# A change to a kernel

A Trainium2 kernel in Tile for eight cores. Each change is traced through the code before it is run; then its result is given, and at the end why.

## The inputs

From the reference program:

~~~python
kernel_name = 'mk_decoder_preln_d1_seqx_r4_030a76'
~~~

The reference program's inputs, by name, type and shape, before any split over the cores:

~~~text
x: bfloat16 [8, 256, 256]
ctx_1024: bfloat16 [8, 77, 256]
L0_attn_Wq: bfloat16 [256, 256]
L0_attn_Wk: bfloat16 [256, 256]
L0_attn_Wv: bfloat16 [256, 256]
L0_attn_Wo: bfloat16 [256, 256]
L0_xattn_Wq: bfloat16 [256, 256]
L0_xattn_bq: bfloat16 [256]
L0_xattn_Wk: bfloat16 [256, 256]
L0_xattn_bk: bfloat16 [256]
L0_xattn_Wv: bfloat16 [256, 256]
L0_xattn_bv: bfloat16 [256]
L0_xattn_Wo: bfloat16 [256, 256]
L0_xattn_bo: bfloat16 [256]
L0_ffn_w1: bfloat16 [1024, 256]
L0_ffn_conv_w: bfloat16 [1024, 1, 3]
L0_ffn_conv_b: bfloat16 [1024]
L0_ffn_w2: bfloat16 [256, 1024]
~~~

## The kernel

This version passes the check below. Lines that stand in the diff are not repeated here, as marked.

~~~python
import concourse.bass as bass
import concourse.tile as tile
from concourse import mybir
from concourse.kernels.custom_comms.mesh import tile_mesh_allgather_device
ALU = mybir.AluOpType
ACT = mybir.ActivationFunctionType
AX = mybir.AxisListType
BF = mybir.dt.bfloat16
FH = mybir.dt.float16
F32 = mybir.dt.float32
P = 128
H = 16
MAGIC = 12582912.0
def input_shard_spec():
    b = (("core_a", "core_b", "hbm"), None, None)
    return {"x": b, "ctx_1024": b, "L0_ffn_w1": b[:2], "L0_ffn_w2": (None, b[0]), "L0_ffn_conv_w": b}
def kernel(tc, ins, outs):
    nc = tc.nc
    out = outs[0]
    V, S, G, T = nc.vector, nc.scalar, nc.gpsimd, nc.tensor
    GROUPS = [list(range(8))]
    with (
        tc.sbuf_pool(name="sb", bufs=1) as sb,
        tc.sbuf_pool(name="wk", bufs=2) as wk,
        tc.psum_pool(name="px", bufs=2) as px,
        tc.psum_pool(name="pu", bufs=2) as pu,
        tc.psum_pool(name="pm", bufs=2) as pm,
        tc.manual_schedule(engines={mybir.EngineType.PE, mybir.EngineType.Activation, mybir.EngineType.DVE}),
    ):
        def pmt(shape, dt=F32):
            return pm.tile(shape, dt, name="m")
        xs = sb.tile([P, 2, 256], BF, name="xs")
        nc.sync.dma_start(out=xs[:], in_=ins["x"][0].rearrange("(t p) d -> p t d", p=P))
        wn = sb.tile([P, 3, 2, 256], BF, name="wn")
        for i, nm in enumerate(["L0_attn_Wq", "L0_attn_Wk", "L0_attn_Wv"]):
            nc.sync.dma_start(out=wn[:, i], in_=ins[nm].rearrange("(t p) d -> p t d", p=P))
        w1s = sb.tile([P, 256], BF, name="w1s")
        nc.sync.dma_start(out=w1s[:], in_=ins["L0_ffn_w1"][:, :])
        w2s = sb.tile([P, 2, P], BF, name="w2s")
        nc.sync.dma_start(out=w2s[:], in_=ins["L0_ffn_w2"].rearrange("(t p) j -> p t j", p=P))
        ctx = sb.tile([P, 256], BF, name="ctx")
        nc.sync.dma_start(out=ctx[0:77, :], in_=ins["ctx_1024"][0])
        won = sb.tile([P, 2, 256], BF, name="won")
        nc.sync.dma_start(out=won[:], in_=ins["L0_attn_Wo"].rearrange("(t p) d -> p t d", p=P))
        xw = {}
        for nm in ["Wk", "Wv", "Wq"]:
            xw[nm] = sb.tile([P, 2, 256], BF, name="x" + nm)
            nc.sync.dma_start(out=xw[nm][:], in_=ins["L0_xattn_" + nm].rearrange("(t p) d -> p t d", p=P))
        xb = sb.tile([1, 4, 256], BF, name="xb")
        for i, nm in enumerate(["bq", "bk", "bv", "bo"]):
            nc.sync.dma_start(out=xb[:, i], in_=ins["L0_xattn_" + nm].rearrange("(a d) -> a d", a=1))
        wop = sb.tile([P, 8, 256], BF, name="wop")
        for j in range(4):
            nc.sync.dma_start(out=wop[32 * j:32 * j + 32], in_=ins["L0_xattn_Wo"].rearrange("(l r) d -> r l d", r=32))
        eps = sb.tile([P, 1], F32, name="eps")
        V.memset(eps[:], 1e-5)
        idb = sb.tile([P, P], BF, name="idb")
        V.memset(idb[:], 0.0)
        G.affine_select(out=idb[:], in_=idb[:], compare_op=ALU.not_equal, fill=1.0, base=0,
                        pattern=[[-1, P]], channel_multiplier=1)
        cw = sb.tile([P, 3], BF, name="cw")
        nc.gpsimd.dma_start(out=cw[:], in_=ins["L0_ffn_conv_w"].rearrange("p a k -> p (a k)"))
        cb = sb.tile([1, 1024], BF, name="cb")
        nc.gpsimd.dma_start(out=cb[:], in_=ins["L0_ffn_conv_b"].rearrange("(a d) -> a d", a=1))
        junk = sb.tile([P, 1], F32, name="junk")
        S.activation(out=junk[:], in_=eps[:], func=ACT.Sqrt)
# ... lines 67 to 75 stand in the diff
        V.memset(F[:], 0.0)
        sgn2 = sb.tile([P, 2, H], F32, name="sgn2")
        V.memset(sgn2[:, 0], 2.0)
        V.memset(sgn2[:, 1], -2.0)
        G.memset(F[:, :, 0, :, 17:19], 1.0)
        G.memset(F[:, :, 1, :, 18:19], 1.0)
        onesr = sb.tile([1, 256], BF, name="onesr")
        V.memset(onesr[:], 1.0)
        nhalf = sb.tile([P, 1], F32, name="nhalf")
# ... lines 85 to 90 stand in the diff
        G.memset(onesf[:], 1.0)
        vn = sb.tile([P, 2, H, 17], BF, name="vn")
        G.memset(vn[:, :, :, 16:17], 1.0)
        wkp = sb.tile([P, 2, H, 32], BF, name="wkp")
        G.memset(wkp[:], 0.0)
        bqp = sb.tile([1, 2, H, 32], BF, name="bqp")
        G.memset(bqp[:], 0.0)
        v2 = sb.tile([P, H, 17], BF, name="v2")
        G.memset(v2[:, :, 16:17], 1.0)
        wqp = sb.tile([P, 2, H, 32], BF, name="wqp")
        xqT = sb.tile([P, 2, 258], FH, name="xqT")
        for c in (0, 257):
            G.memset(xqT[:, :, c:c + 1], 0.0)
        msk = sb.tile([P, 4, 4, 17], BF, name="msk")
        G.memset(msk[:], 0.0)
        for j in range(4):
            G.memset(msk[32 * j:32 * j + 32, :, j, :], -1.0)
# ... lines 108 to 126 stand in the diff
            V.tensor_scalar(out=xh[:, t], in0=xs[:, t], scalar1=mva[:, t, 0:1], scalar2=rsa[:, t:t + 1],
                            op0=ALU.subtract, op1=ALU.mult)
        def transpose_rows(src, ident):
            ps = pmt([P, 2, 256], src.dtype)
            for t in range(2):
                for b in range(2):
                    T.transpose(out=ps[:, b, t * P:(t + 1) * P], in_=src[:, t, b * P:(b + 1) * P], identity=ident[:])
            return ps
        wT = sb.tile([P, 2, 768], BF, name="wT")
        def weight_T(i):
            ps = pmt([P, 2, 256], BF)
            for dt in range(2):
                for ot in range(2):
                    T.transpose(out=ps[:, dt, ot * P:ot * P + P], in_=wn[:, i, ot, dt * P:(dt + 1) * P], identity=idb[:])
            S.copy(out=wT[:, :, i * 256:(i + 1) * 256], in_=ps[:])
        weight_T(0)
        weight_T(1)
        xT = sb.tile([P, 2, 256], BF, name="xT")
        ps = transpose_rows(xh, idb)
        V.tensor_copy(out=xT[:], in_=ps[:])
        pa = sb.tile([P, 2], F32, name="pa")
        V.tensor_reduce(out=pa[:, 0:1], in_=w1s[:], axis=AX.X, op=ALU.add, apply_absolute_value=True)
        V.tensor_reduce(out=pa[:, 1:2], in_=w2s[:].rearrange("p t j -> p (t j)"), axis=AX.X, op=ALU.add,
                        apply_absolute_value=True)
        pall = sb.tile([P, 8, 2], F32, name="pall")
        tile_mesh_allgather_device(tc, pall[:], pa[:], "R p f -> S p R f", replica_groups=GROUPS)
        weight_T(2)
        woT = sb.tile([P, 2, 256], BF, name="woT")
        ps = pmt([P, 2, 256], BF)
        for dt in range(2):
            for ot in range(2):
                T.transpose(out=ps[:, dt, ot * P:ot * P + P], in_=won[:, ot, dt * P:(dt + 1) * P], identity=idb[:])
        S.copy(out=woT[:], in_=ps[:])
        for dt in range(2):
            G.tensor_copy(out=wkp[:, dt, :, 0:16], in_=xw["Wk"][:, dt].rearrange("p (h e) -> p h e", e=16))
        G.tensor_copy(out=bqp[:, :, :, 0:16], in_=xb[:, 0:2].rearrange("p a (h e) -> p a h e", e=16))
        G.tensor_tensor(out=dg[:], in0=idb[:].unsqueeze(1).to_broadcast([P, 3, P]),
                        in1=cw[:].unsqueeze(2).to_broadcast([P, 3, P]), op=ALU.mult)
        G.memset(wqp[:], 0.0)
        for dt in range(2):
            G.tensor_copy(out=wqp[:, dt, :, 0:16], in_=xw["Wq"][:, dt].rearrange("p (h e) -> p h e", e=16))
        nrm = sb.tile([P, 2, 2 * H], F32, name="nrm")
        am1 = sb.tile([P, 2, 2 * H], F32, name="am1")
        r = sb.tile([P, 2, 2, H], F32, name="r")
        qk_ps = pu.tile([P, 2, 512], F32, name="u")
        for t in range(2):
            for dt in range(2):
                T.matmul(qk_ps[:, t], lhsT=xT[:, dt, t * P:(t + 1) * P], rhs=wT[:, dt, 0:512], start=dt == 0, stop=dt == 1)
        sqs = []
        for t in range(2):
            sq = wk.tile([P, 512], F32, name="sq")
            S.activation(out=sq[:], in_=qk_ps[:, t], func=ACT.Square)
            sqs.append(sq)
# ... lines 180 to 224 stand in the diff
            for a in range(2):
                for gi in range(2):
                    T.transpose(out=FTp[g2][:, a, 0, gi * 256 + t * P:gi * 256 + (t + 1) * P],
                                in_=F[:, t, a, 8 * g2 + 4 * gi:8 * g2 + 4 * gi + 4, :].rearrange("p h e -> p (h e)"),
                                identity=idh[:])
        def feature_evac(g2):
            V.tensor_copy(out=FT[0][:, 2 * g2:2 * g2 + 2], in_=FTp[g2][:, 0, 0].rearrange("p (g n) -> p g n", g=2))
            S.copy(out=FT[1][:, 2 * g2:2 * g2 + 2], in_=FTp[g2][:, 1, 0].rearrange("p (g n) -> p g n", g=2))
        feature_T(0, 0)
        feature_T(0, 1)
        feature_evac(0)
        feature_T(1, 0)
        feature_T(1, 1)
        feature_evac(1)
        def u_mm(pr):
            gi, jj = pr // 2, pr % 2
            u = pu.tile([P, 2, 2, 256], F32, name="u")
            for j2 in range(2):
                j = 2 * jj + j2
                for mt in range(2):
                    T.matmul(u[:, j2, mt], lhsT=FT[1][32 * j:32 * j + 18, gi, mt * P:(mt + 1) * P],
                             rhs=FT[0][32 * j:32 * j + 18, gi, :], start=True, stop=True, skip_group_check=True)
            return u
        us = {0: u_mm(0)}
        kvp = pmt([P, 4, 68])
        for gi in range(4):
            for t in range(2):
                T.matmul(kvp[:, gi], lhsT=F[:, t, 1, 4 * gi:4 * gi + 4, :].rearrange("p h e -> p (h e)"),
# ... lines 253 to 299 stand in the diff
        def first(pr):
            uf = us[pr][:].rearrange("p a b n -> p (a b n)")
            xx = wk.tile([P, 1024], FH, name="xx", bufs=4)
            xxs[pr] = xx
            if KINDS[pr] == "D":
                sq1 = wk.tile([P, 1024], F32, name="sq1")
                S.activation(out=sq1[:], in_=uf, func=ACT.Square, bias=1.0)
                return sq1
            up = wk.tile([P, 1024], FH, name="up")
            up2 = wk.tile([P, 1024], FH, name="up2")
            V.tensor_scalar(out=up[:], in0=uf, scalar1=0.0, scalar2=None, op0=ALU.max)
            V.tensor_scalar(out=up2[:], in0=up[:], scalar1=2.0, scalar2=None, op0=ALU.add)
            eng = G if KINDS[pr] == "P" else V
            eng.tensor_tensor(out=xx[:], in0=up2[:], in1=up[:], op=ALU.mult)
            return None
        def clamp(pr, sq1):
            V.tensor_scalar(out=xxs[pr][:], in0=sq1[:], scalar1=-1.0, scalar2=0.0, op0=ALU.add, op1=ALU.max)
        def root(pr):
            z = wk.tile([P, 2, 2, 256], FH, name="z", bufs=3)
            S.activation(out=z[:].rearrange("p a b n -> p (a b n)"), in_=xxs[pr][:], func=ACT.Sqrt)
            zs[pr] = z
        def accum(pr):
            gi, jj = pr // 2, pr % 2
            for j2 in range(2):
                h = 4 * gi + 2 * jj + j2
                for nt in range(2):
                    for mt in range(2):
                        T.matmul(acc[nt][:, h * 17:(h + 1) * 17], lhsT=zs[pr][:, j2, mt, nt * P:(nt + 1) * P],
# ... lines 328 to 337 stand in the diff
        accum(0)
        clamp(2, s2)
# ... lines 340 to 345 stand in the diff
        root(2)
        accum(2)
        root(3)
        clamp(5, s5)
        us[7] = u_mm(7)
        accum(3)
        first(6)
        root(5)
        accum(5)
        first(7)
        root(4)
        accum(4)
        root(6)
# ... lines 359 to 383 stand in the diff
        x1h = sb.tile([P, 2, 256], BF, name="x1h")
        for t in range(2):
            V.tensor_scalar(out=x1h[:, t], in0=xres[t][:], scalar1=mvb[:, t, 0:1], scalar2=rsb[:, t:t + 1],
                            op0=ALU.subtract, op1=ALU.mult)
        x1T = sb.tile([P, 2, 256], BF, name="x1T")
        ps = transpose_rows(x1h, idb)
        for dt in range(2):
            V.tensor_copy(out=x1T[:, dt].rearrange("p (t l b) -> p t l b", b=16, t=2),
                          in_=ps[:, dt].rearrange("p (b l t) -> p t l b", b=16, t=2))
        q2T = sb.tile([P, 4, 256], BF, name="q2T")
        for gp in range(2):
            ps = pmt([P, 2, 256])
            for g2 in range(2):
                gi = 2 * gp + g2
                for dt in range(2):
                    T.matmul(ps[:, g2], lhsT=wqp[:, dt, 4 * gi:4 * gi + 4, :].rearrange("p h e -> p (h e)"),
                             rhs=x1T[:, dt], start=dt == 0, stop=dt == 1)
# ... lines 401 to 430 stand in the diff
        ps = pmt([P, 4, P], BF)
        for h4 in range(4):
            T.transpose(out=ps[:, h4], in_=a2[:, h4].rearrange("p j t e -> p (j t e)"), identity=idb[:])
        V.tensor_copy(out=a2T[:].rearrange("p l h b -> p h l b"), in_=ps[:].rearrange("p h (l b) -> p h l b", b=16))
        for t in range(2):
            T.matmul(xres[t][:], lhsT=onesr[:, 0:P], rhs=xb[:, 3], start=False, stop=False, skip_group_check=True)
        for l in range(8):
# ... lines 438 to 449 stand in the diff
        V.reciprocal(out=sc[:], in_=am[:])
        ve = sb.tile([P, 2], F32, name="ve")
# ... lines 452 to 512 stand in the diff
~~~

## The check

Each version is built for the chip and then run in the instruction-level simulator with its race detector on. The run must end, and the outputs must be finite and agree with the reference within bounds. A version can fail by a data race, a semaphore race, a deadlock, NaN or inf, wrong values, a read of memory that it has not written, or a refusal by the build. The simulator fills memory that was never written with NaN and refuses most reads of bytes that still belong to an earlier tile. Tile gives a tile its slot at its first write; tiles of one tag take their slots in the order in which the code first writes them, while other ready work may be reordered; a deadlock over slots is found when the kernel is built.

## Change 1, to the kernel above

~~~diff
--- before.py
+++ after.py
@@ -67,9 +67,9 @@
         dz = sb.tile([P, 512], BF, name="dz")
         V.memset(dz[:], 0.0)
         def warm(n):
-            d = pu.tile([P, 1024], F32, name="u")
+            d = pmt([P, 512])
             for i in range(n):
-                T.matmul(d[:, 512 * (i % 2):512 * (i % 2) + 512], lhsT=dz[:, 0:P], rhs=dz[:], start=True, stop=True,
+                T.matmul(d[:], lhsT=dz[:, 0:P], rhs=dz[:], start=True, stop=True,
                          skip_group_check=True)
         warm(7)
         F = sb.tile([P, 2, 2, H, 32], FH, name="F")
@@ -85,6 +85,11 @@
         V.memset(nhalf[:], -0.5)
         off = sb.tile([P, 1], F32, name="off")
         V.memset(off[:], -1536.0)
+        poff = sb.tile([P, 1], F32, name="poff")
+        V.memset(poff[:], 1536.0)
+        pm1 = sb.tile([P, 2], F32, name="pm1")
+        V.memset(pm1[:, 0:1], 1.0)
+        V.memset(pm1[:, 1:2], -1.0)
         idh = sb.tile([P, P], FH, name="idh")
         G.tensor_copy(out=idh[:], in_=idb[:])
         onesf = sb.tile([P, P], F32, name="onesf")
@@ -108,19 +113,21 @@
         kv0 = sb.tile([P, 272], BF, name="kv0")
         G.memset(kv0[:], 0.0)
         dg = sb.tile([P, 3, P], BF, name="dg")
-        def stats(src, mv, t):
-            st = wk.tile([P, 6], F32, name="st")
-            V.bn_stats(out=st[:], in_=src)
-            V.bn_aggr(out=mv[:, t], in_=st[:])
+        def stats(src, nm):
+            mv = sb.tile([P, 2, 2], F32, name="mv" + nm)
+            st = sb.tile([P, 2, 6], F32, name="st" + nm)
+            for t in range(2):
+                V.bn_stats(out=st[:, t], in_=src[t])
+            for t in range(2):
+                V.bn_aggr(out=mv[:, t], in_=st[:, t])
+            return mv
         def inv_std(mv, nm):
             sd = sb.tile([P, 2], F32, name="sd" + nm)
             S.activation(out=sd[:], in_=mv[:, :, 1], func=ACT.Sqrt, bias=eps[:])
             rs = sb.tile([P, 2], F32, name="rs" + nm)
             V.reciprocal(out=rs[:], in_=sd[:])
             return rs
-        mva = sb.tile([P, 2, 2], F32, name="mva")
-        for t in range(2):
-            stats(xs[:, t], mva, t)
+        mva = stats([xs[:, 0], xs[:, 1]], "a")
         rsa = inv_std(mva, "a")
         xh = sb.tile([P, 2, 256], BF, name="xh")
         for t in range(2):
@@ -180,45 +187,69 @@
         FTp = [pu.tile([P, 2, 2, 512], FH, name="u")]
         for t in range(2):
             V.tensor_reduce(out=nrm[:, t], in_=sqs[t][:].rearrange("p (h e) -> p h e", e=16), axis=AX.X, op=ALU.add)
-            V.tensor_scalar(out=am1[:, t], in0=nrm[:, t], scalar1=-1.0, scalar2=None, op0=ALU.add)
-            V.reciprocal(out=r[:, t].rearrange("p a h -> p (a h)"), in_=am1[:, t])
-            g = wk.tile([P, 2, H], F32, name="g")
-            V.tensor_tensor(out=g[:], in0=r[:, t], in1=sgn2[:], op=ALU.mult)
-            S.activation(out=F[:, t, 0, :, 16], in_=r[:, t, 0], func=ACT.Copy, scale=2.0)
-            S.activation(out=F[:, t, 1, :, 16], in_=r[:, t, 1], func=ACT.Copy, scale=2.0, bias=1.0)
-            S.activation(out=F[:, t, 1, :, 17], in_=r[:, t, 1], func=ACT.Copy, scale=2.0)
+        V.tensor_scalar(out=am1[:], in0=nrm[:], scalar1=-1.0, scalar2=None, op0=ALU.add)
+        V.reciprocal(out=r[:].rearrange("p t a h -> p t (a h)"), in_=am1[:])
+        g = sb.tile([P, 2, 2, H], F32, name="g")
+        V.tensor_tensor(out=g[:], in0=r[:], in1=sgn2[:].unsqueeze(1).to_broadcast([P, 2, 2, H]), op=ALU.mult)
+        for t in range(2):
             V.tensor_tensor(out=F[:, t, :, :, 0:16],
                             in0=qk_ps[:, t].rearrange("p (a h e) -> p a h e", a=2, e=16),
-                            in1=g[:].unsqueeze(3).to_broadcast([P, 2, H, 16]), op=ALU.mult)
+                            in1=g[:, t].unsqueeze(3).to_broadcast([P, 2, H, 16]), op=ALU.mult)
+        ctxT = sb.tile([P, 2, 77], BF, name="ctxT")
+        ps = pmt([P, 2, 78], BF)
+        for dt in range(2):
+            T.transpose(out=ps[:, dt, 0:77], in_=ctx[0:77, dt * P:(dt + 1) * P], identity=idb[0:77, 0:77])
+        S.copy(out=ctxT[:], in_=ps[:, :, 0:77])
+        ps = pmt([P, 2, 4])
+        for a in range(2):
+            for gi in range(4):
+                T.matmul(ps[:, a, gi:gi + 1], lhsT=bqp[:, a, 4 * gi:4 * gi + 4, :].rearrange("p h e -> p (h e)"),
+                         rhs=onesr[:, 0:1], start=True, stop=True, skip_group_check=True)
+        bcol = sb.tile([P, 2, 4], F32, name="bcol")
+        S.copy(out=bcol[:], in_=ps[:])
+        k2T = sb.tile([P, 4, 77], BF, name="k2T")
+        ps = pmt([P, 4, 77])
+        for gi in range(4):
+            for dt in range(2):
+                T.matmul(ps[:, gi], lhsT=wkp[:, dt, 4 * gi:4 * gi + 4, :].rearrange("p h e -> p (h e)"),
+                         rhs=ctxT[:, dt], start=dt == 0, stop=dt == 1)
+        for gi in range(4):
+            S.activation(out=k2T[:, gi], in_=ps[:, gi], func=ACT.Identity, bias=bcol[:, 1, gi:gi + 1])
+        ps = pmt([P, 256])
+        for dt in range(2):
+            T.matmul(ps[0:77], lhsT=ctxT[:, dt], rhs=xw["Wv"][:, dt], start=dt == 0, stop=False)
+        T.matmul(ps[0:77], lhsT=onesr[:, 0:77], rhs=xb[:, 2], start=False, stop=True)
+        S.copy(out=v2[0:77, :, 0:16], in_=ps[0:77].rearrange("p (h e) -> p h e", e=16))
+        for t in range(2):
             ps = pmt([P, 256])
             for dt in range(2):
                 T.matmul(ps[:], lhsT=xT[:, dt, t * P:(t + 1) * P], rhs=wT[:, dt, 512:768], start=dt == 0, stop=dt == 1)
             S.copy(out=vn[:, t, :, 0:16], in_=ps[:].rearrange("p (h e) -> p h e", e=16))
-            if t == 0:
-                ctxT = sb.tile([P, 2, 77], BF, name="ctxT")
-                ps = pmt([P, 2, 78], BF)
-                for dt in range(2):
-                    T.transpose(out=ps[:, dt, 0:77], in_=ctx[0:77, dt * P:(dt + 1) * P], identity=idb[0:77, 0:77])
-                S.copy(out=ctxT[:], in_=ps[:, :, 0:77])
-                ps = pmt([P, 2, 4])
-                for a in range(2):
-                    for gi in range(4):
-                        T.matmul(ps[:, a, gi:gi + 1], lhsT=bqp[:, a, 4 * gi:4 * gi + 4, :].rearrange("p h e -> p (h e)"),
-                                 rhs=onesr[:, 0:1], start=True, stop=True, skip_group_check=True)
-                bcol = sb.tile([P, 2, 4], F32, name="bcol")
-                V.tensor_copy(out=bcol[:], in_=ps[:])
-                k2T = sb.tile([P, 4, 77], BF, name="k2T")
-                ps = pmt([P, 4, 77])
-                for gi in range(4):
-                    for dt in range(2):
-                        T.matmul(ps[:, gi], lhsT=wkp[:, dt, 4 * gi:4 * gi + 4, :].rearrange("p h e -> p (h e)"),
-                                 rhs=ctxT[:, dt], start=dt == 0, stop=dt == 1)
-                V.tensor_tensor(out=k2T[:], in0=ps[:], in1=bcol[:, 1].unsqueeze(2).to_broadcast([P, 4, 77]), op=ALU.add)
-                ps = pmt([P, 256])
-                for dt in range(2):
-                    T.matmul(ps[0:77], lhsT=ctxT[:, dt], rhs=xw["Wv"][:, dt], start=dt == 0, stop=False)
-                T.matmul(ps[0:77], lhsT=onesr[:, 0:77], rhs=xb[:, 2], start=False, stop=True)
-                S.copy(out=v2[0:77, :, 0:16], in_=ps[0:77].rearrange("p (h e) -> p h e", e=16))
+        S.activation(out=F[:, :, 0, :, 16], in_=r[:, :, 0], func=ACT.Copy, scale=2.0)
+        S.activation(out=F[:, :, 1, :, 16], in_=r[:, :, 1], func=ACT.Copy, scale=2.0, bias=1.0)
+        S.activation(out=F[:, :, 1, :, 17], in_=r[:, :, 1], func=ACT.Copy, scale=2.0)
+        psw = pmt([P, 8, 2])
+        T.matmul(psw[:], lhsT=onesf[:], rhs=pall[:], start=True, stop=True)
+        ws = sb.tile([P, 2], F32, name="ws")
+        V.tensor_reduce(out=ws[:], in_=psw[:].rearrange("p r a -> p a r"), axis=AX.X, op=ALU.add)
+        thr = sb.tile([P, 2, 2], F32, name="thr")
+        V.tensor_scalar(out=thr[:, 0], in0=ws[:], scalar1=0.5 / 262144.0, scalar2=0.5e-5, op0=ALU.mult, op1=ALU.max)
+        V.tensor_scalar(out=thr[:, 1], in0=ws[:], scalar1=-0.5 / 262144.0, scalar2=-0.5e-5, op0=ALU.mult, op1=ALU.min)
+        mw = sb.tile([P, 2], F32, name="mw")
+        V.tensor_scalar(out=mw[:], in0=ws[:], scalar1=1.0 / 262144.0, scalar2=1e-5, op0=ALU.mult, op1=ALU.max)
+        mwn = sb.tile([P, 2], F32, name="mwn")
+        G.tensor_tensor(out=mwn[:], in0=mw[:, 0:1].to_broadcast([P, 2]), in1=pm1[:], op=ALU.mult)
+        warm(5)
+        def ternary(w, a, nm):
+            hi = sb.tile([P, 256], BF, name="hi" + nm)
+            G.tensor_tensor(out=hi[:], in0=w, in1=thr[:, 0, a:a + 1].to_broadcast([P, 256]), op=ALU.is_gt)
+            lo = sb.tile([P, 256], BF, name="lo" + nm)
+            G.tensor_tensor(out=lo[:], in0=w, in1=thr[:, 1, a:a + 1].to_broadcast([P, 256]), op=ALU.is_lt)
+            q = sb.tile([P, 256], BF, name="q" + nm)
+            G.tensor_tensor(out=q[:], in0=hi[:], in1=lo[:], op=ALU.subtract)
+            return q
+        q1 = ternary(w1s[:], 0, "1")
+        q2 = ternary(w2s[:].rearrange("p t j -> p (t j)"), 1, "2")
         FTp.append(pu.tile([P, 2, 2, 512], FH, name="u"))
         FT = [sb.tile([P, 4, 256], FH, name=f"FT{a}") for a in range(2)]
         def feature_T(g2, t):
@@ -253,47 +284,6 @@
                          rhs=vn[:, t, 4 * gi:4 * gi + 4, :].rearrange("p h e -> p (h e)"),
                          start=t == 0, stop=t == 1)
         us[1] = u_mm(1)
-        kvs = sb.tile([P, 4, 68], BF, name="kvs")
-        V.tensor_tensor(out=kvs[:], in0=kvp[:], in1=msk[:].rearrange("p g j e -> p g (j e)"), op=ALU.mult)
-        G.tensor_copy(out=kv0[:, 0:68], in_=kvs[:, 0])
-        psw = pmt([P, 8, 2])
-        T.matmul(psw[:], lhsT=onesf[:], rhs=pall[:], start=True, stop=True)
-        mw = sb.tile([P, 2], F32, name="mw")
-        V.tensor_reduce(out=mw[:], in_=psw[:].rearrange("p r a -> p a r"), axis=AX.X, op=ALU.add)
-        V.tensor_scalar(out=mw[:], in0=mw[:], scalar1=1.0 / 262144.0, scalar2=1e-5, op0=ALU.mult, op1=ALU.max)
-        thr = sb.tile([P, 2, 2], F32, name="thr")
-        V.tensor_scalar(out=thr[:, 0], in0=mw[:], scalar1=0.5, scalar2=None, op0=ALU.mult)
-        V.tensor_scalar(out=thr[:, 1], in0=mw[:], scalar1=-0.5, scalar2=None, op0=ALU.mult)
-        def ternary(w, a, nm):
-            hi = sb.tile([P, 256], BF, name="hi" + nm)
-            G.tensor_scalar(out=hi[:], in0=w, scalar1=thr[:, 0, a:a + 1], scalar2=None, op0=ALU.is_gt)
-            lo = sb.tile([P, 256], BF, name="lo" + nm)
-            G.tensor_scalar(out=lo[:], in0=w, scalar1=thr[:, 1, a:a + 1], scalar2=None, op0=ALU.is_lt)
-            q = sb.tile([P, 256], BF, name="q" + nm)
-            G.tensor_tensor(out=q[:], in0=hi[:], in1=lo[:], op=ALU.subtract)
-            return q
-        q1 = ternary(w1s[:], 0, "1")
-        q2 = ternary(w2s[:].rearrange("p t j -> p (t j)"), 1, "2")
-        mine = sb.tile([P, 1024], BF, name="mine")
-        for dt in range(2):
-            ps = pmt([P, 384])
-            T.matmul(ps[:], lhsT=q1[:, dt * P:(dt + 1) * P], rhs=dg[:].rearrange("p k j -> p (k j)"), start=True, stop=True)
-            S.copy(out=mine[:, dt * 384:(dt + 1) * 384], in_=ps[:])
-        ps = pmt([P, 256], BF)
-        for ot in range(2):
-            T.transpose(out=ps[:, ot * P:(ot + 1) * P], in_=q2[:, ot * P:(ot + 1) * P], identity=idb[:])
-        S.copy(out=mine[:, 768:1024], in_=ps[:])
-        wall = sb.tile([P, 8, 1024], BF, name="wall")
-        tile_mesh_allgather_device(tc, wall[:], mine[:], "R p f -> S p R f", replica_groups=GROUPS)
-        acc = [px.tile([P, 272], F32, name="x") for _ in range(2)]
-        for nt in range(2):
-            for gi in range(4):
-                if gi == 0:
-                    T.matmul(acc[nt][:], lhsT=FT[0][:, 0, nt * P:(nt + 1) * P], rhs=kv0[:], start=True, stop=False,
-                             skip_group_check=True)
-                else:
-                    T.matmul(acc[nt][:, gi * 68:(gi + 1) * 68], lhsT=FT[0][:, gi, nt * P:(nt + 1) * P],
-                             rhs=kvs[:, gi], start=False, stop=False, skip_group_check=True)
         KINDS = ("D", "P", "D", "B", "P", "D", "B", "B")
         zs = {}
         xxs = {}
@@ -328,10 +318,22 @@
                                  rhs=vn[:, mt, h, :], start=False, stop=mt == 1, skip_group_check=True)
         s0 = first(0)
         first(1)
+        kvs = sb.tile([P, 4, 68], BF, name="kvs")
+        V.tensor_tensor(out=kvs[:], in0=kvp[:], in1=msk[:].rearrange("p g j e -> p g (j e)"), op=ALU.mult)
+        G.tensor_copy(out=kv0[:, 0:68], in_=kvs[:, 0])
         us[2] = u_mm(2)
         clamp(0, s0)
         s2 = first(2)
         us[3] = u_mm(3)
+        acc = [px.tile([P, 272], F32, name="x") for _ in range(2)]
+        for nt in range(2):
+            for gi in range(4):
+                if gi == 0:
+                    T.matmul(acc[nt][:], lhsT=FT[0][:, 0, nt * P:(nt + 1) * P], rhs=kv0[:], start=True, stop=False,
+                             skip_group_check=True)
+                else:
+                    T.matmul(acc[nt][:, gi * 68:(gi + 1) * 68], lhsT=FT[0][:, gi, nt * P:(nt + 1) * P],
+                             rhs=kvs[:, gi], start=False, stop=False, skip_group_check=True)
         root(0)
         first(3)
         us[4] = u_mm(4)
@@ -340,6 +342,17 @@
         us[5] = u_mm(5)
         root(1)
         accum(1)
+        mine = sb.tile([P, 1024], BF, name="mine")
+        for dt in range(2):
+            ps = pmt([P, 384])
+            T.matmul(ps[:], lhsT=q1[:, dt * P:(dt + 1) * P], rhs=dg[:].rearrange("p k j -> p (k j)"), start=True, stop=True)
+            S.copy(out=mine[:, dt * 384:(dt + 1) * 384], in_=ps[:])
+        ps = pmt([P, 256], BF)
+        for ot in range(2):
+            T.transpose(out=ps[:, ot * P:(ot + 1) * P], in_=q2[:, ot * P:(ot + 1) * P], identity=idb[:])
+        S.copy(out=mine[:, 768:1024], in_=ps[:])
+        wall = sb.tile([P, 8, 1024], BF, name="wall")
+        tile_mesh_allgather_device(tc, wall[:], mine[:], "R p f -> S p R f", replica_groups=GROUPS)
         first(4)
         s5 = first(5)
         us[6] = u_mm(6)
@@ -359,25 +372,26 @@
         accum(6)
         root(7)
         accum(7)
-        xres = [px.tile([P, 256], F32, name="x") for _ in range(2)]
-        for t in range(2):
-            T.matmul(xres[t][:], lhsT=idb[:], rhs=xs[:, t], start=True, stop=False, skip_group_check=True)
         at = sb.tile([P, 2, 256], BF, name="at")
+        a3s = [acc[nt][:].rearrange("p (h e) -> p h e", e=17) for nt in range(2)]
+        rec1 = [sb.tile([P, H, 1], F32, name=f"rec1{nt}") for nt in range(2)]
         for nt in range(2):
-            a3 = acc[nt][:].rearrange("p (h e) -> p h e", e=17)
-            rec = wk.tile([P, H, 1], F32, name="rec")
-            V.reciprocal(out=rec[:], in_=a3[:, :, 16:17])
+            V.reciprocal(out=rec1[nt][:], in_=a3s[nt][:, :, 16:17])
+        for nt in range(2):
+            a3, rec = a3s[nt], rec1[nt]
             V.tensor_tensor(out=at[:, nt].rearrange("p (h e) -> p h e", e=16), in0=a3[:, :, 0:16],
                             in1=rec[:].to_broadcast([P, H, 16]), op=ALU.mult)
         atT = sb.tile([P, 2, 256], BF, name="atT")
         ps = transpose_rows(at, idb)
         V.tensor_copy(out=atT[:], in_=ps[:])
-        mvb = sb.tile([P, 2, 2], F32, name="mvb")
+        xres = [px.tile([P, 256], F32, name="x") for _ in range(2)]
+        for t in range(2):
+            T.matmul(xres[t][:], lhsT=idb[:], rhs=xs[:, t], start=True, stop=False, skip_group_check=True)
         for t in range(2):
             for dt in range(2):
                 T.matmul(xres[t][:], lhsT=atT[:, dt, t * P:(t + 1) * P], rhs=woT[:, dt], start=False, stop=dt == 1,
                          skip_group_check=True)
-            stats(xres[t][:], mvb, t)
+        mvb = stats([xres[0][:], xres[1][:]], "b")
         rsb = inv_std(mvb, "b")
         junk2 = sb.tile([P, 1], F32, name="junk2")
         S.activation(out=junk2[:], in_=rsb[:, 0:1], func=ACT.Exp)
@@ -401,30 +415,42 @@
             V.tensor_scalar(out=q2T[:, 2 * gp], in0=ps[:, 0], scalar1=bcol[:, 0, 2 * gp:2 * gp + 1], scalar2=None, op0=ALU.add)
             S.activation(out=q2T[:, 2 * gp + 1], in_=ps[:, 1], func=ACT.Identity, bias=bcol[:, 0, 2 * gp + 1:2 * gp + 2])
         acc2 = [pmt([P, 272]) for _ in range(2)]
-        for gp in range(2):
-            for jj in range(2):
-                u = pu.tile([P, 2, 2, 256], F32, name="u")
-                for j2 in range(2):
-                    j = 2 * jj + j2
-                    for g2 in range(2):
-                        gi = 2 * gp + g2
-                        T.matmul(u[0:77, j2, g2], lhsT=k2T[32 * j:32 * j + 16, gi, :],
-                                 rhs=q2T[32 * j:32 * j + 16, gi, :], start=True, stop=True, skip_group_check=True)
-                pt = wk.tile([P, 2, 2, 256], BF, name="pt")
-                S.activation(out=pt[0:77], in_=u[0:77], func=ACT.Exp, scale=0.25)
-                for j2 in range(2):
-                    for g2 in range(2):
-                        h = 4 * (2 * gp + g2) + 2 * jj + j2
-                        for nt in range(2):
-                            T.matmul(acc2[nt][:, h * 17:(h + 1) * 17], lhsT=pt[0:77, j2, g2, nt * P:(nt + 1) * P],
-                                     rhs=v2[0:77, h, :], start=True, stop=True, skip_group_check=True)
+        def scores(i):
+            gp, jj = i // 2, i % 2
+            u = pu.tile([P, 2, 2, 256], F32, name="u")
+            for j2 in range(2):
+                j = 2 * jj + j2
+                for g2 in range(2):
+                    gi = 2 * gp + g2
+                    T.matmul(u[0:77, j2, g2], lhsT=k2T[32 * j:32 * j + 16, gi, :],
+                             rhs=q2T[32 * j:32 * j + 16, gi, :], start=True, stop=True, skip_group_check=True)
+            pt = wk.tile([P, 2, 2, 256], BF, name="pt")
+            S.activation(out=pt[0:77], in_=u[0:77], func=ACT.Exp, scale=0.25)
+            return pt
+        def values(i, pt):
+            gp, jj = i // 2, i % 2
+            for j2 in range(2):
+                for g2 in range(2):
+                    h = 4 * (2 * gp + g2) + 2 * jj + j2
+                    for nt in range(2):
+                        T.matmul(acc2[nt][:, h * 17:(h + 1) * 17], lhsT=pt[0:77, j2, g2, nt * P:(nt + 1) * P],
+                                 rhs=v2[0:77, h, :], start=True, stop=True, skip_group_check=True)
+        pts = [scores(0), scores(1)]
+        for i in range(4):
+            if i + 2 < 4:
+                pts.append(scores(i + 2))
+            values(i, pts[i])
+        pt = pts[3]
         junk3 = sb.tile([P, 1], F32, name="junk3")
         S.activation(out=junk3[0:77], in_=pt[0:77, 1, 1, 0:1], func=ACT.Silu)
         a2 = sb.tile([P, 4, 4, 2, 16], BF, name="a2")
-        for t in range(2):
-            a3 = acc2[t][:].rearrange("p (j h e) -> p j h e", e=17, j=4)
-            rec = wk.tile([P, 4, 4, 1], F32, name="rec2")
-            V.reciprocal(out=rec[:], in_=a3[:, :, :, 16:17])
+        a3s = [acc2[t][:].rearrange("p (j h e) -> p j h e", e=17, j=4) for t in range(2)]
+        rec2 = [sb.tile([P, 4, 4, 1], F32, name=f"rec2{t}") for t in range(2)]
+        for t in range(2):
+            V.reciprocal(out=rec2[t][:], in_=a3s[t][:, :, :, 16:17])
+        warm(4)
+        for t in range(2):
+            a3, rec = a3s[t], rec2[t]
             V.tensor_tensor(out=a2[:, :, :, t].rearrange("p h j e -> p j h e"), in0=a3[:, :, :, 0:16],
                             in1=rec[:].to_broadcast([P, 4, 4, 16]), op=ALU.mult)
         a2T = sb.tile([P, 8, 4, 16], BF, name="a2T")
@@ -438,12 +464,15 @@
             for j in range(4):
                 T.matmul(xres[j // 2][64 * (j % 2):64 * (j % 2) + 64], lhsT=a2T[32 * j:32 * j + 32, l].rearrange("p h b -> p (h b)"),
                          rhs=wop[32 * j:32 * j + 32, l], start=False, stop=l == 7, skip_group_check=True)
-        mvc = sb.tile([P, 2, 2], F32, name="mvc")
+        warm(9)
+        mvc = stats([xres[0][:], xres[1][:]], "c")
         xd = sb.tile([P, 2, 256], F32, name="xd")
+        x2s = sb.tile([P, 2, 256], F32, name="x2s")
         am = sb.tile([P, 2], F32, name="am")
-        for t in range(2):
-            stats(xres[t][:], mvc, t)
-            V.tensor_scalar(out=xd[:, t], in0=xres[t][:], scalar1=mvc[:, t, 0:1], scalar2=None, op0=ALU.subtract)
+        V.tensor_scalar(out=xd[:, 0], in0=xres[0][:], scalar1=mvc[:, 0, 0:1], scalar2=None, op0=ALU.subtract)
+        S.activation(out=xd[:, 1], in_=xres[1][:], func=ACT.Identity, scale=-1.0, bias=mvc[:, 1, 0:1])
+        for t in range(2):
+            S.copy(out=x2s[:, t], in_=xres[t][:])
             V.tensor_reduce(out=am[:, t:t + 1], in_=xd[:, t], axis=AX.X, op=ALU.max, apply_absolute_value=True)
         V.tensor_scalar(out=am[:], in0=am[:], scalar1=1e-5 * 1e-5 ** 0.5, scalar2=1.0 / 127.0, op0=ALU.max, op1=ALU.mult)
         sc = sb.tile([P, 2], F32, name="sc")
@@ -452,61 +481,102 @@
         G.tensor_scalar(out=ve[:], in0=mvc[:, :, 1], scalar1=1e-5, scalar2=None, op0=ALU.add)
         rsc = sb.tile([P, 2], F32, name="rsc")
         G.tensor_tensor(out=rsc[:], in0=ve[:], in1=nhalf[:].to_broadcast([P, 2]), op=ALU.pow)
-        G.tensor_tensor(out=rsc[:], in0=rsc[:], in1=mw[:, 0:1].to_broadcast([P, 2]), op=ALU.mult)
+        G.tensor_tensor(out=rsc[:], in0=rsc[:], in1=mwn[:], op=ALU.mult)
+        xr16 = sb.tile([P, 2, 256], FH, name="xr16")
+        xq = sb.tile([P, 2, 256], FH, name="xq")
+        for t in range(2):
+            V.tensor_scalar(out=xr16[:, t], in0=xd[:, t], scalar1=sc[:, t:t + 1], scalar2=1536.0, op0=ALU.mult, op1=ALU.add)
         deq = sb.tile([P, 2], F32, name="deq")
         V.tensor_tensor(out=deq[:], in0=rsc[:], in1=am[:], op=ALU.mult)
-        xr16 = sb.tile([P, 2, 256], FH, name="xr16")
-        xq = sb.tile([P, 2, 256], FH, name="xq")
-        for t in range(2):
-            V.tensor_scalar(out=xr16[:, t], in0=xd[:, t], scalar1=sc[:, t:t + 1], scalar2=1536.0, op0=ALU.mult, op1=ALU.add)
+        for t in range(2):
             V.tensor_scalar(out=xq[:, t], in0=xr16[:, t], scalar1=1536.0, scalar2=deq[:, t:t + 1], op0=ALU.subtract, op1=ALU.mult)
         ps = transpose_rows(xq, idh)
         V.tensor_copy(out=xqT[:, :, 1:257], in_=ps[:])
         w1v = wall[:, :, 0:768].rearrange("p r (d k j) -> p r d k j", d=2, k=3)
-        y = sb.tile([P, 2, 256], BF, name="y")
-        every = sb.tile([P, 8, 512], BF, name="every")
+        hps = []
         for t in range(2):
             hp = pu.tile([P, 1024], F32, name="u")
-            hs = wk.tile([P, 1024], F32, name="hs")
-            a2h = wk.tile([P, 2], F32, name="a2h")
+            hps.append(hp)
+        hs = [sb.tile([P, 1024], F32, name=f"hs{t}") for t in range(2)]
+        hq = [sb.tile([P, 1024], FH, name=f"hq{t}") for t in range(2)]
+        hqT = [sb.tile([P, 8, P], BF, name=f"hqT{t}") for t in range(2)]
+        a2h = [sb.tile([P, 2], F32, name=f"a2h{t}") for t in range(2)]
+        sc2 = [sb.tile([P, 1], F32, name=f"sc2{t}") for t in range(2)]
+        fs = [sb.tile([P, 1], F32, name=f"fs{t}") for t in range(2)]
+        ys = [sb.tile([P, 256], BF, name=f"y{t}") for t in range(2)]
+        half = lambda a, hf: a[:, hf * 512:(hf + 1) * 512]
+        def up_mm(t, hf):
+            o = half(hps[t], hf)
+            T.matmul(o, lhsT=onesr[:, 0:P], rhs=half(cb, hf), start=True, stop=False)
+            n = 0
+            for dt in range(2):
+                for k in range(3):
+                    n += 1
+                    T.matmul(o, lhsT=xqT[:, dt, t * P + k:t * P + k + P], rhs=w1v[:, 4 * hf:4 * hf + 4, dt, k],
+                             start=False, stop=n == 6)
+        def silu(t, hf):
+            S.activation(out=half(hs[t], hf), in_=half(hps[t], hf), func=ACT.Silu)
+        def rowmax(t, hf):
+            V.tensor_reduce(out=a2h[t][:, hf:hf + 1], in_=half(hs[t], hf), axis=AX.X, op=ALU.max, apply_absolute_value=True)
+        def scales(t):
+            am2 = sb.tile([P, 1], F32, name=f"am2{t}")
+            V.tensor_tensor(out=am2[:], in0=a2h[t][:, 0:1], in1=a2h[t][:, 1:2], op=ALU.max)
+            V.tensor_scalar(out=am2[:], in0=am2[:], scalar1=1e-5, scalar2=1.0 / 127.0, op0=ALU.max, op1=ALU.mult)
+            V.reciprocal(out=sc2[t][:], in_=am2[:])
+            G.tensor_tensor(out=fs[t][:], in0=am2[:], in1=mw[:, 1:2], op=ALU.mult)
+        def quant(t, hf, act):
+            if act:
+                S.activation(out=half(hq[t], hf), in_=half(hs[t], hf), func=ACT.Identity, scale=sc2[t][:], bias=poff[:])
+            else:
+                V.tensor_scalar(out=half(hq[t], hf), in0=half(hs[t], hf), scalar1=sc2[t][:], scalar2=1536.0,
+                                op0=ALU.mult, op1=ALU.add)
+        def turn(t, hf):
+            ps = pmt([P, 4, P], FH)
+            for j in range(4):
+                T.transpose(out=ps[:, j], in_=hq[t][:, (4 * hf + j) * P:(4 * hf + j + 1) * P], identity=idh[:])
+            return ps
+        def evac(t, hf, ps, act):
+            if act:
+                S.activation(out=hqT[t][:, 4 * hf:4 * hf + 4], in_=ps[:], func=ACT.Identity, bias=off[:])
+            else:
+                V.tensor_scalar(out=hqT[t][:, 4 * hf:4 * hf + 4], in0=ps[:], scalar1=-1536.0, scalar2=None, op0=ALU.add)
+        def down(t):
+            po = px.tile([P, 256], F32, name="x")
+            for j in range(8):
+                T.matmul(po[:], lhsT=hqT[t][:, j], rhs=wall[:, j, 768:1024], start=j == 0, stop=j == 7)
+            V.scalar_tensor_tensor(out=ys[t][:], in0=po[:], scalar=fs[t][:], in1=x2s[:, t], op0=ALU.mult, op1=ALU.add)
+        for t in range(2):
             for hf in range(2):
-                o = hp[:, hf * 512:(hf + 1) * 512]
-                T.matmul(o, lhsT=onesr[:, 0:P], rhs=cb[:, hf * 512:(hf + 1) * 512], start=True, stop=False)
-                n = 0
-                for dt in range(2):
-                    for k in range(3):
-                        n += 1
-                        T.matmul(o, lhsT=xqT[:, dt, t * P + k:t * P + k + P], rhs=w1v[:, 4 * hf:4 * hf + 4, dt, k],
-                                 start=False, stop=n == 6)
-                S.activation(out=hs[:, hf * 512:(hf + 1) * 512], in_=o, func=ACT.Silu)
-                V.tensor_reduce(out=a2h[:, hf:hf + 1], in_=hs[:, hf * 512:(hf + 1) * 512], axis=AX.X, op=ALU.max,
-                                apply_absolute_value=True)
-            am2 = wk.tile([P, 1], F32, name="am2")
-            V.tensor_tensor(out=am2[:], in0=a2h[:, 0:1], in1=a2h[:, 1:2], op=ALU.max)
-            V.tensor_scalar(out=am2[:], in0=am2[:], scalar1=1e-5, scalar2=1.0 / 127.0, op0=ALU.max, op1=ALU.mult)
-            sc2 = wk.tile([P, 1], F32, name="sc2")
-            V.reciprocal(out=sc2[:], in_=am2[:])
-            fs = wk.tile([P, 1], F32, name="fs")
-            G.tensor_tensor(out=fs[:], in0=am2[:], in1=mw[:, 1:2], op=ALU.mult)
-            hq = wk.tile([P, 1024], FH, name="hq")
-            hqT = wk.tile([P, 8, P], BF, name="hqT")
-            for hf in range(2):
-                V.tensor_scalar(out=hq[:, hf * 512:(hf + 1) * 512], in0=hs[:, hf * 512:(hf + 1) * 512], scalar1=sc2[:],
-                                scalar2=1536.0, op0=ALU.mult, op1=ALU.add)
-                ps = pmt([P, 4, P], FH)
-                for j in range(4):
-                    T.transpose(out=ps[:, j], in_=hq[:, (4 * hf + j) * P:(4 * hf + j + 1) * P], identity=idh[:])
-                if hf == 0:
-                    S.activation(out=hqT[:, 0:4], in_=ps[:], func=ACT.Identity, bias=off[:])
-                else:
-                    V.tensor_scalar(out=hqT[:, 4:8], in0=ps[:], scalar1=-1536.0, scalar2=None, op0=ALU.add)
-            po = pmt([P, 256])
-            for j in range(8):
-                T.matmul(po[:], lhsT=hqT[:, j], rhs=wall[:, j, 768:1024], start=j == 0, stop=j == 7)
-            po_s = wk.tile([P, 256], F32, name="po_s")
-            S.activation(out=po_s[:], in_=po[:], func=ACT.Copy, scale=fs[:])
-            V.tensor_tensor(out=y[:, t], in0=po_s[:], in1=xres[t][:], op=ALU.add)
-        tile_mesh_allgather_device(tc, every[:], y[:].rearrange("p t d -> p (t d)"), "R p f -> S p R f",
-                                   replica_groups=GROUPS)
-        nc.sync.dma_start(out=out.rearrange("r (t p) d -> p r t d", p=P),
-                          in_=every[:].rearrange("p r (t d) -> p r t d", t=2))
+                up_mm(t, hf)
+        silu(0, 0)
+        rowmax(0, 0)
+        silu(0, 1)
+        rowmax(0, 1)
+        scales(0)
+        silu(1, 0)
+        quant(0, 0, False)
+        quant(0, 1, False)
+        p0 = turn(0, 0)
+        p1 = turn(0, 1)
+        evac(0, 0, p0, True)
+        rowmax(1, 0)
+        evac(0, 1, p1, False)
+        silu(1, 1)
+        down(0)
+        rowmax(1, 1)
+        scales(1)
+        quant(1, 0, False)
+        quant(1, 1, True)
+        p0 = turn(1, 0)
+        p1 = turn(1, 1)
+        evac(1, 0, p0, False)
+        evac(1, 1, p1, True)
+        down(1)
+        ev = [sb.tile([P, 8, 256], BF, name=f"ev{t}") for t in range(2)]
+        ov = out.rearrange("r (t p) d -> t p r d", p=P)
+        with tc.collective(replica_groups=GROUPS, shared_outs=[ev[0][:], ev[1][:]], sems=2) as cc:
+            for t in range(2):
+                cc.remote_dma_broadcast_einops(ev[t][:], ys[t][:], remote_sem=cc.sems[t], repeat="R p f -> S p R f")
+                cc.wait_inc(cc.sems[t], 16, acquire=[ev[t][:]])
+        for t in range(2):
+            nc.sync.dma_start(out=ov[t], in_=ev[t][:])
~~~

### Trace

1. The diff, hunk by hunk.
 - `warm` moves from `pu` tag "u" to `pmt` (pm tag "m", [P,512] F32).
 - New constants `poff`, `pm1`; `stats` now returns `mv` and owns `st`+nm.
 - q/k normalisation is batched over t; ctx, `bcol`, `k2T`, `v2` evacuations go to Scalar; `psw`, `thr`, `mw`, `ternary` come earlier, plus a new `mwn` and `warm(5)`.
 - `kvs`, `acc`, `mine`/`wall` move later; `xres` (px "x") follows `atT`.
 - Cross attention becomes `scores`/`values`, with wk "pt" pipelined; `warm(4)`, `warm(9)`.
 - Third norm: `xd[:,1]` negated, `x2s` added, `rsc` times `mwn`.
 - FFN split into helpers with per-t tiles; `po` moves to px; the output gather becomes one `tc.collective` with two semaphores.

2. PSUM size. "u" is [P,2,2,256] F32 = 4096 B, two banks, times 2 = 4. "m" is at most 512 F32 = 2048 B, times 2 = 2 banks. "x" is 1088 B, padded to one bank, times 2 = 2. The total is 8 of 8. `FTp` is 2·2·512·2 = 4096 B, still two banks. It fits.

3. "u" order: `qk_ps`, `FTp[0]`, `FTp[1]`, us[0]... `FTp[1]` takes `qk_ps`'s slot, whose last reader is the F product for t=1, earlier on Vector. us[0] waits for `feature_evac(0)`, us[1] for `feature_evac(1)`, us[2] for `first(0)`, us[3] for `first(1)`. Each reader precedes its successor's first write in the code.

4. Normalisation shapes. `am1` is [P,2,32] against `nrm` [P,2,32]; `r` [P,2,2,H] is viewed as `p t (a h)`. `sgn2[:].unsqueeze(1)` gives [P,1,2,H], broadcast to [P,2,2,H]; `g[:, t]` is [P,2,H]. `F[:, :, 0, :, 16]` is [P,2,H], as is `r[:, :, 0]`. The three Scalar writes fill columns 16 and 17 before `feature_T`. The columns match the removed ones.

5. Early `psw`. It reads `onesf` (memset by G) and `pall` (gather already issued after `pa`). The tensor engine now blocks there for the peers. Could a peer need this core's later work? Its contribution `pa` comes from Vector ahead of `ws`, and the gather precedes in the code. No cycle.
 Values: 0.5·max(w/N, 1e-5) equals max(0.5w/N, 0.5e-5), and the negative side takes `min` with -0.5e-5. `thr`, `mw` agree with the old ones. `ternary` uses tensor_tensor with SBUF operands [P,256] and a stepped-0 broadcast, all legal memory for GpSimd, which sees no PSUM here.

6. pm turn-over round `warm(5)`: v t=0, v t=1, `psw`, then d. d takes the slot of v t=1, freed by a Scalar copy whose inputs are already issued. d has no reader, so it frees after its last matmul. `kvp` then holds a slot until `kvs`; between them, of the PSUM tiles, only "u" tiles are written. `kvs` sits after `first(1)` on Vector and needs only `kvp` and `msk`. Closed.

7. `acc` comes after `us[3]`: is any `accum` earlier? `accum(0)` is printed after `first(3)`/`us[4]`, so later. The gi=0 matmul over all 272 columns has `start=True`, the rest `start=False`. The Trainium skill's PSUM page says the start flag clears bits for the whole bank, so it must come first per bank; it does, and each acc has its own bank. `mine` reads q1, q2, `dg`, all from GpSimd before. The gather of `wall` is read only in the FFN.

8. `xres` after `atT`: its px slots are those of `acc`, last read by the two `at` products. The tensor engine's transposes of `at` already wait on them. The residual start matmul, then `woT` with `start=False`, keep their order. `stats` runs after both groups, on new tiles stb, mvb.

9. The pipelined "pt", bufs=2: does scores(2) wait for values(0), which the code writes later? scores(0) and scores(1) take pt slots 0 and 1. At i=0: scores(2) issues matmuls into u (slot of u0, freed by exp 0), and exp 2 on Scalar wants pt slot 0, held until values(0). The tensor engine's own order is mm2, values(0), mm3, values(1), values(2), values(3). mm2 does not need pt2; values(0) needs only pt0. So values(0) runs, exp 2 proceeds, mm3 needs exp 1 only, values(1) frees slot 1 for exp 3. Scalar waits on the tensor engine, the tensor engine never waits on a blocked Scalar entry. A slot wait is attached to the first write and releases depend on all accessors, so program-text order across engines is not needed; the removed `xres` placement, written before `at` read `acc`, had the same backward form and built. No cycle.

10. `warm(4)`: acc2[0] and acc2[1] hold both "m" slots. d is written by the tensor engine, in code before the a2 products on Vector that last read acc2. Vector's products need `rec2` and acc2, already issued, and nothing from d. The tensor engine stalls until the t=0 product, then runs; the a2 transpose tile follows in acc2[1]'s slot. Slow, not circular. `warm(9)` takes a slot freed by d.

11. Sign for t=1: `xd[:,1]` = mean − x. `am` uses absolute values. `xr16` = -x·sc + 1536, range 1409 to 1663, where fp16 steps by 1, rounding symmetric. `rsc`·`mwn` has `pm1` = -1 at column 1, so `deq[:,1]` is negative, restoring the sign. Biases `mvc[:,1,0:1]` are [P,1]. Correct. `mwn` is written by G after `mw` and `pm1` from Vector, with dependencies tracked.

12. FFN. `hps` take both "u" slots, freed by exps 2 and 3. Vector: rowmax(0,·), scales(0), quant(0,·), rowmax(1,0), evac(0,1), product of down(0), rowmax(1,1)... Scalar: silu(0,0), silu(0,1), silu(1,0), evac(0,0), silu(1,1), quant(1,1), evac(1,1). Tensor: turn(0,0), turn(0,1), down(0), turn(1,·), down(1). down(0) needs both evacs, both earlier on their engines; turn(1,0) takes the slot freed by evac(0,0). `po` takes xres[0]'s slot, last read by the `x2s` copy; the second takes xres[1]'s. No cycle. `poff`, `off`, `sc2`, `fs` are written before use; one PSUM input per Vector product.

13. Output. For t=0, `ys[0]` is broadcast into `ev[0]` with sems[0], then awaited at 16; t=1 uses sems[1]. Distinct semaphores leave no increment able to satisfy the other wait. Each core sends t=0 before waiting for it, and `fs[1]` precedes the collective. `shared_outs` names both buffers and each wait acquires the buffer the output DMA reads. `ov[t]` is [P,8,256], as is `ev[t]`. How 16 splits over eight senders lies in the helper's body, left out; nothing printed contradicts it.

14. Weighing. Every slot wait resolves in one direction, values are algebraically unchanged, and each new name has a writer. The riskiest access is exp 2 writing the reused pt slot, closed by values(0) standing free in the tensor engine's own order; next is the hand-written collective, closed by one semaphore and acquire per half. A pass is forecast, with residual doubt on the collective's count.

Verdict before the run: it passes the check (chance of passing: 77 in 100).

### Result

The version was refused by the build.

~~~text
AssertionError: tensor_tensor on nc.gpsimd: is_gt with in0 dt.bfloat16, in1 dt.float32 and out dt.bfloat16 has no Pool-engine datapath: with a floating-point out the Pool engine runs only pow, or add, subtract and mult on floating-point inputs (neuron-cc: NCC_IBIR766 "the Pool engine only supports pow/add/subtract/mult for float TensorTensor", or NCC_IXCG966 / NCC_IXCG083 when in0 is a 32- or 64-bit integer); use nc.vector.tensor_tensor
~~~

## Trying a fix

The message refuses a `tensor_tensor` on `nc.gpsimd` with `is_gt`, in0 bfloat16, in1 float32 and out bfloat16. With a floating-point output, that form runs only pow, or add, subtract and mult. The change set this off in `ternary`: `hi` now compares bfloat16 `w` with a broadcast of the F32 tile `thr` as a second tensor. The `lo` line has the same slip with `is_lt` and would be refused next. Step 5 looked at memory and shape, not at the operation. A repair can supply both comparisons in a form that Pool runs. The removed lines did so with `G.tensor_scalar` and `thr` as a [P, 1] scalar, and that version built. Restoring that form keeps `ternary` early and off Vector, whose order is manual. The other printed Pool `tensor_tensor` lines use mult, subtract or pow.

~~~diff
--- before.py
+++ after.py
@@ -243,7 +243,7 @@
         def ternary(w, a, nm):
             hi = sb.tile([P, 256], BF, name="hi" + nm)
-            G.tensor_tensor(out=hi[:], in0=w, in1=thr[:, 0, a:a + 1].to_broadcast([P, 256]), op=ALU.is_gt)
+            G.tensor_scalar(out=hi[:], in0=w, scalar1=thr[:, 0, a:a + 1], scalar2=None, op0=ALU.is_gt)
             lo = sb.tile([P, 256], BF, name="lo" + nm)
-            G.tensor_tensor(out=lo[:], in0=w, in1=thr[:, 1, a:a + 1].to_broadcast([P, 256]), op=ALU.is_lt)
+            G.tensor_scalar(out=lo[:], in0=w, scalar1=thr[:, 1, a:a + 1], scalar2=None, op0=ALU.is_lt)
             q = sb.tile([P, 256], BF, name="q" + nm)
             G.tensor_tensor(out=q[:], in0=hi[:], in1=lo[:], op=ALU.subtract)
~~~

Both comparisons return to the instruction form that the passing kernel used, with the same dtypes and the same [P, 1] slices of `thr`, so the refusal should go. Values and space are unchanged, and `q1` and `q2` are still written before `mine`. The build stopped early, so later parts of the change are untested: the slot waits round `warm(4)` and "pt", and the hand-written collective with its count of 16. They carry most of the remaining doubt. Chance of passing: 77 in 100.

The patched version passed the check.

The run confirms that putting both comparisons back in the `tensor_scalar` form removes the refusal and that the rest of the change, with its slot waits and its collective, passes; the patched version was not run on a chip. The patch cures the fault for the check and gives up only the `tensor_tensor` form of the two lines. They were patched together, so a refusal of `is_lt` by itself was not shown.

## Why change 1 failed

The deciding rule comes from the build's message: an engine's instruction form accepts only certain operations, and a comparison is not among those of a Pool `tensor_tensor` with a floating-point output. The kernel before the change had both comparisons on `G` too; the `tensor_scalar` form protected them.

On a chip. The build refuses this version, so no program exists and nothing reaches a chip.

The trace in hindsight. Step 5 went wrong: "`ternary` uses tensor_tensor with SBUF operands [P,256] and a stepped-0 broadcast, all legal memory for GpSimd, which sees no PSUM here." That the engine has the operation in this form was assumed. The diff showed the instruction changing from `tensor_scalar` to `tensor_tensor` under `is_gt` and `is_lt`, while every other Pool `tensor_tensor` printed uses `mult`, `subtract` or `pow`. That contrast marked the comparison as the unproved operation.

Step 1 says that the ctx and `v2` evacuations go to Scalar, but the removed lines already had them there as `S.copy`; only those of `bcol` and `k2T` move from Vector. Step 13 leaves open how 16 splits over eight senders: each adds 2 to the receiver's semaphore. Its "then awaited at 16" is also wrong of the call itself: `cc.wait_inc` only declares the count, and the later DMA that reads `ev[t]` waits for it through `acquire=`. The patched version keeps these parts.

To carry over. When a change writes a Pool `tensor_tensor`, or turns a `tensor_scalar` into one, check the operation itself as well as memory and shape: with a floating-point output only pow, or add, subtract and mult on floating-point inputs, are accepted, so comparisons are refused.
